# A change to a kernel

A Trainium2 kernel in raw Bass. Each change is traced through the code before it is run; then its result is given, and at the end why.

## The inputs

From the reference program:

~~~python
kernel_name = 'mk_recurrent_d1_jaxref_r8_073b31'
_drawn_inputs = setup_inputs
def setup_inputs(seed: int=0):
    np.random.seed(seed)
    _w = jnp.asarray
    def _L0_attn_setup():
        import jax, jax.numpy as jnp
        import numpy as np
        D_MODEL = 256
        NHEAD = 16
        LN_EPS = 1e-05
        key = jax.random.key(seed)
        ks = jax.random.split(key, 6)
        scale = 1.0 / np.sqrt(D_MODEL)
        return {'x': jax.random.normal(ks[0], (4, 512, D_MODEL), dtype=jnp.float32), 'Wq': jax.random.normal(ks[1], (D_MODEL, D_MODEL), dtype=jnp.float32) * scale, 'Wv': jax.random.normal(ks[2], (D_MODEL, D_MODEL), dtype=jnp.float32) * scale, 'Wg': jax.random.normal(ks[3], (D_MODEL, D_MODEL), dtype=jnp.float32) * scale, 'Wo': jax.random.normal(ks[4], (D_MODEL, D_MODEL), dtype=jnp.float32) * scale, 'beta': jnp.full((NHEAD,), -0.2, dtype=jnp.float32), 'ln_g': jnp.ones((D_MODEL,), dtype=jnp.float32), 'ln_b': jnp.zeros((D_MODEL,), dtype=jnp.float32)}
    _L0_attn_in = _L0_attn_setup()
    def _L0_ffn_setup():
        import jax, jax.numpy as jnp
        import numpy as np
        NUM_EXPERTS = 8
        TOP_K = 2
        key = jax.random.key(seed)
        ks = jax.random.split(key, 5)
        B, L, D, H = (2, 256, 256, 512)
        return {'layer_input': jax.random.normal(ks[0], (B, L, D), jnp.float32), 'router_weight': jax.random.normal(ks[1], (NUM_EXPERTS, D), jnp.float32) * 0.02, 'w_in': jax.random.normal(ks[2], (NUM_EXPERTS, 2 * H, D), jnp.float32) * 0.02, 'w_out': jax.random.normal(ks[3], (NUM_EXPERTS, D, H), jnp.float32) * 0.02, 'bias': jax.random.normal(ks[4], (D,), jnp.float32) * 0.02}
    _L0_ffn_in = _L0_ffn_setup()
    _d = {'L0_attn_x': _L0_attn_in['x'], 'L0_attn_Wq': _L0_attn_in['Wq'], 'L0_attn_Wv': _L0_attn_in['Wv'], 'L0_attn_Wg': _L0_attn_in['Wg'], 'L0_attn_Wo': _L0_attn_in['Wo'], 'L0_attn_beta': _L0_attn_in['beta'], 'L0_attn_ln_g': _L0_attn_in['ln_g'], 'L0_attn_ln_b': _L0_attn_in['ln_b'], 'L0_ffn_router_weight': _L0_ffn_in['router_weight'], 'L0_ffn_w_in': _L0_ffn_in['w_in'], 'L0_ffn_w_out': _L0_ffn_in['w_out'], 'L0_ffn_bias': _L0_ffn_in['bias']}
    _x0 = _d['L0_attn_x']
    _d['L0_attn_x'] = jax.random.normal(jax.random.fold_in(jax.random.key(seed), 1), (8, 512, 256), dtype=_x0.dtype)
    del _x0
    return _d
def setup_inputs(seed=0):
    import zlib
    import numpy as np
    out = dict(_drawn_inputs(seed))
    spreads = {'L0_attn_beta': (-0.20000000298023224, 0.6),
     'L0_attn_ln_g': (1.0, 0.6),
     'L0_attn_ln_b': (0.0, 0.8)}
    factors = {'L0_attn_Wq': 6.976,
     'L0_attn_Wv': 6.883,
     'L0_attn_Wg': 7.312,
     'L0_attn_Wo': 6.877,
     'L0_ffn_router_weight': 8.0,
     'L0_ffn_w_in': 8.0,
     'L0_ffn_w_out': 8.0,
     'L0_ffn_bias': 37.82}
    for name, (base, spread) in spreads.items():
        noise = np.random.default_rng([zlib.crc32(name.encode()), seed]).standard_normal(out[name].shape)
        drawn = base * np.exp(spread * noise) if base else spread * noise
        out[name] = jnp.asarray(drawn.astype(out[name].dtype))
    for name, factor in factors.items():
        out[name] = (out[name] * factor).astype(out[name].dtype)
    return out
~~~

## The kernel

This version passes the check below. Parts that the changes do not touch are left out, as marked.

~~~python
from contextlib import ExitStack
import numpy as np
import concourse.bass as bass
from concourse import mybir
F32, F16, I32 = mybir.dt.float32, mybir.dt.float16, mybir.dt.int32
ALU, ACT, AX = mybir.AluOpType, mybir.ActivationFunctionType, mybir.AxisListType
P = 128
B, S, D = 8, 512, 256
T = B * S
NT = T // P
KD = D // P
TPC = S // P
CH = B
NH = 16
E, HID, TOPK = 8, 512, 2
KH = HID // P
BLOCK = 256
SB = BLOCK // P
PAIRS = TOPK * T // BLOCK
SINGLES = E - 1
BLOCKS = PAIRS + SINGLES
UNIT_ROWS = P
LIST = PAIRS + E
REGION = T + BLOCK
SLOTS = E * REGION + BLOCK
META = 4
ROW = D + META
EW = KD * 2 * HID + KH * D
W_CHUNKS = CH - 2
PIECES = 4
PIECE = E * EW // (W_CHUNKS * PIECES)
STAGES = 4
X_EARLY = 7
AHEAD = 4
GROUPS = 2
GT = NT // GROUPS
GC = CH // GROUPS
WSCALE = 16.0
EPS = 1e-5
MASKED = -3.0e38
ROWS_OUT = T + P
N_SCATTERS = TOPK * NT
SCATTERS_FIRST = 14
SCATTERS_IN = (9, 9, 8, 8, 8, 8, 0, 0)
POOL_ADDS = (1, 3, 5)
def repeat(eng, peeled, end, stride, body):
    for i in range(0, peeled, stride):
        body(i)
    with eng.Fori(peeled, end - stride + 1, stride) as i:
        body(i)
def units(b):
    return SB if not isinstance(b, int) or b < PAIRS else 1
def units_before(b, i):
    if not isinstance(b, int):
        return b if i == 0 else b - 1
    return sum(units(a) for a in range(i, b, 2))
def units_upto(b, i):
    if not isinstance(b, int):
        return b + 2 if i == 0 else b + 1
    return sum(units(a) for a in range(i, b + 1, 2))
def scatters_other(b, i):
    if not isinstance(b, int):
        return b if i == 0 else b + 1
    return sum(units(a) for a in range(1 - i, b, 2))
def build(nc, x, wq, wv, wg, wo, beta, ln_g, ln_b, router, w_exp, bias, out):
    ctx = ExitStack()
    with ctx:
        def sb(name, shape, dt=F32):
            return ctx.enter_context(nc.sbuf_tensor(name, shape, dt))
        def sem(name):
            return ctx.enter_context(nc.semaphore(name))
        slots_dram = nc.dram_tensor("slots_dram", (SLOTS, ROW), F32).ap()
        y_dram = nc.dram_tensor("y_dram", (ROWS_OUT, D), F32).ap()
# ... lines 74 to 77 left out
        rows_raw = sb("rows_raw", [P, NT * ROW])
# ... lines 79 to 82 left out
        WORK = 5 * KD * S + STAGES * PIECE
# ... lines 84 to 114 left out
        ys = [part(rows_raw, SB * D).rearrange("p (s d) -> p s d", d=D) for _ in range(2)]
        is_first, gate_c, dest_f = [[part(rows_raw, SB) for _ in range(2)] for _ in range(3)]
        dest = [part(rows_raw, SB).bitcast(I32) for _ in range(2)]
        one_in = part(rows_raw, SINGLES * META).rearrange("p (n r) -> p n r", r=META)
        one_first, one_gate = [part(rows_raw, SINGLES) for _ in range(2)]
        one_dest = part(rows_raw, SINGLES).bitcast(I32)
# ... lines 121 to 123 left out
        res = [part(w_raw, TPC * D).rearrange("p (t d) -> p t d", t=TPC) for _ in range(CH)]
# ... lines 125 to 169 left out
        blk_e = sb("blk_e", [P, BLOCKS])
        blk_off = sb("blk_off", [1, BLOCKS], I32)
        blk_row = sb("blk_row", [1, BLOCKS], I32)
        pos_i = [sb(f"pos_i{c}", [P, NT], I32) for c in range(TOPK)]
        bankA, bankB, bankC, bankD = [
            ctx.enter_context(nc.psum_tensor(f"bank{n}", [P, 2, 512], F32)) for n in "ABCD"]
        AB = [bankA, bankB]
# ... lines 177 to 179 left out
        def silu_ps(c):
            return (bankA, bankB, bankC, bankD)[c % 4]
        def gt_ps(i):
            return AB[i][:, 0, :].rearrange("p (m n) -> p m n", m=KH)
        def flat(a):
            return a.rearrange("p m n -> p (m n)")
        x_loaded = [sem(f"x_loaded{i}") for i in range(2)]
# ... lines 187 to 189 left out
        consts, pool_step = sem("consts"), sem("pool_step")
# ... lines 191 to 207 left out
        x_early_loaded, x_late_loaded = sem("x_early_loaded"), sem("x_late_loaded")
        slot_loaded = [sem(f"slot_loaded{i}") for i in range(2)]
        meta_loaded, xt_loaded = [[sem(f"{n}{i}") for i in range(2)] for n in ("meta_loaded", "xt_loaded")]
        slot_hi_ready, slot_lo_ready, h_ps, y_ps, y_sb = map(
            sem, ("slot_hi_ready", "slot_lo_ready", "h_ps", "y_ps", "y_sb"))
        sil_ready, g_ready, g_hi_ready, g_split = map(
            sem, ("sil_ready", "g_ready", "g_hi_ready", "g_split"))
        one_h_ps, one_sil, one_g, one_gt_ps, one_g_hi, one_split = map(
            sem, ("one_h_ps", "one_sil", "one_g", "one_gt_ps", "one_g_hi", "one_split"))
        meta_ready, one_meta_loaded, one_meta_ready, dest_ready = map(
            sem, ("meta_ready", "one_meta_loaded", "one_meta_ready", "dest_ready"))
        y_scattered = [sem(f"y_scattered{i}") for i in range(2)]
        y_loaded = [sem(f"y_loaded{c}") for c in range(CH)]
        moe_silu, gated, dve_added, pool_added = map(sem, ("moe_silu", "gated", "dve_added", "pool_added"))
# ... lines 222 to 229 left out
        def _(sp):
# ... lines 231 to 259 left out
            sp.wait_ge(pads_filled, 16 * (E + 1))
            sp.wait_ge(rows_scattered, 16 * N_SCATTERS)
            def load_slots(b, i):
                row = sp.value_load(blk_row[0:1, bass.ds(b, 1)], min_val=0, max_val=E * REGION // P)
                sp.dma_start(slot_in[i][:, 0:units(b), :], slots_v[:, bass.ds(row, units(b)), 0:D])\
                  .then_inc(slot_loaded[i], 16)
            def load_meta(b, i):
                if not isinstance(b, int) or b >= 2:
                    sp.wait_ge(meta_ready, b - 1)
                row = sp.value_load(blk_row[0:1, bass.ds(b, 1)], min_val=0, max_val=E * REGION // P)
                sp.dma_start(meta_in[i], slots_v[:, bass.ds(row, SB), D:ROW]).then_inc(meta_loaded[i], 16)
            def transpose_slots(b, i):
                sp.wait_ge(slot_lo_ready, b + 1)
                if isinstance(b, int) and b >= PAIRS + 2:
                    sp.wait_ge(one_h_ps, b - PAIRS - 1)
                elif not isinstance(b, int) or b >= 2:
                    sp.wait_ge(h_ps, b * 2 - 2)
                if not isinstance(b, int) or 2 <= b < BLOCKS - 2:
                    load_slots(b + 2, i)
                for s in range(units(b)):
                    sp.dma_start_transpose(xT[i][:, :, s * P:s * P + P],
                                           split16[i][:, s, :, :].rearrange("p h d -> p (h d)"))\
                      .then_inc(xt_loaded[i], 16)
# ... lines 283 to 289 left out
                load_meta(b, b)
            def next_slots(b, i):
                transpose_slots(b, i)
                if not isinstance(b, int) or 3 <= b < PAIRS + 1:
                    load_meta(b - 1, 1 - i)
            def two(b):
                next_slots(b, 0)
                next_slots(b + 1, 1)
                for c in range(b - 2, min(b, X_EARLY)) if isinstance(b, int) and b >= 2 else ():
                    if c == 0:
                        sp.wait_ge(w_lo_ready, W_CHUNKS * PIECES)
                        sp.wait_ge(o_ps, CH)
                    tiles = slice(c * TPC, (c + 1) * TPC)
                    sp.dma_start(x_early[:, tiles, :].rearrange("p t d -> p (t d)"), x_again[:, c, :])\
                      .then_inc(x_early_loaded, 16)
                for n in range(b - 2, min(b, SINGLES)) if isinstance(b, int) else ():
                    row = sp.value_load(blk_row[0:1, PAIRS + n:PAIRS + n + 1], min_val=0,
                                        max_val=E * REGION // P)
                    sp.dma_start(one_in[:, n:n + 1, :], slots_v[:, bass.ds(row, 1), D:ROW])\
                      .then_inc(one_meta_loaded, 16)
            for b in range(2, X_EARLY + 3, 2):
                two(b)
            with sp.Fori(X_EARLY + 3, PAIRS - 3, 2) as b:
                two(b)
            for b in range(PAIRS - 2, BLOCKS):
                next_slots(b, b % 2)
            sp.wait_ge(y_ps, BLOCKS)
            sp.dma_start(flat(x_late), x_again[:, X_EARLY, :]).then_inc(x_late_loaded, 16)
            for i in range(2):
                sp.wait_ge(y_scattered[i], 16 * units_before(BLOCKS, i))
# ... lines 320 to 330 left out
        def _(pool):
# ... lines 332 to 398 left out
                done = end
            n_meta = n[0]
            def meta(b, i, first):
                pool.wait_ge(meta_loaded[i], b * 8 + 16 if i == 0 else b * 8 + 8)
                if not first:
                    pool.wait_ge(y_sb, b - 1)
                e_b = blk_e[:, bass.ds(b, 1)].to_broadcast([P, SB])
                pool.tensor_tensor(is_first[i][:, :], meta_in[i][:, :, 0], e_b, ALU.subtract)\
                    .then_inc(pool_step, 1)
                pool.wait_ge(pool_step, b * 3 + n_meta + 1)
                pool.tensor_tensor(spare[:, i:i + 1], spare[:, 6:7], spare[:, 6:7], ALU.add)
                pool.tensor_scalar(is_first[i][:, :], is_first[i][:, :], 0.0, None, ALU.is_equal)\
                    .then_inc(pool_step, 1)
                pool.wait_ge(pool_step, b * 3 + n_meta + 2)
                pool.tensor_tensor(gate_c[i][:, :], meta_in[i][:, :, 1], is_first[i][:, :], ALU.mult)\
                    .then_inc(pool_step, 1)
                pool.wait_ge(pool_step, b * 3 + n_meta + 3)
                pool.tensor_tensor(gate_c[i][:, :], gate_c[i][:, :], meta_in[i][:, :, 2], ALU.add)
                pool.tensor_copy(dest_f[i][:, :], meta_in[i][:, :, 3]).then_inc(meta_ready, 1)
            def meta_ones():
                pool.wait_ge(one_meta_loaded, 16 * SINGLES)
                before = n_meta + 3 * PAIRS
                pool.tensor_tensor(one_first, one_in[:, :, 0], blk_e[:, PAIRS:BLOCKS], ALU.subtract)\
                    .then_inc(pool_step, 1)
                pool.wait_ge(pool_step, before + 1)
                pool.tensor_scalar(one_first, one_first, 0.0, None, ALU.is_equal).then_inc(pool_step, 1)
                pool.wait_ge(pool_step, before + 2)
                pool.tensor_tensor(one_gate, one_in[:, :, 1], one_first, ALU.mult).then_inc(pool_step, 1)
                pool.wait_ge(pool_step, before + 3)
                pool.tensor_tensor(one_gate, one_gate, one_in[:, :, 2], ALU.add)
                pool.tensor_copy(one_dest, one_in[:, :, 3]).then_inc(one_meta_ready, 1)
            def scatter_y(b, i, first=False):
                ones = isinstance(b, int) and b >= PAIRS
                pool.wait_ge(y_sb, b + 1)
                if first:
                    pool.wait_ge(y_started, 16 * (NT // (2 * TPC) + 1))
                else:
                    pool.wait_ge(y_scattered[1 - i], 16 * scatters_other(b, i))
                if not ones:
                    pool.wait_ge(meta_ready, b + 1)
                    if not isinstance(b, int) or b >= 2:
                        pool.wait_ge(y_scattered[i], 16 * units_before(b, i))
                    pool.tensor_tensor(spare[:, 2 + i:3 + i], spare[:, 6:7], spare[:, 6:7], ALU.add)
                    pool.tensor_copy(dest[i][:, :], dest_f[i][:, :]).then_inc(dest_ready, 1)
                    pool.wait_ge(dest_ready, b + 1)
                    pool.tensor_tensor(behind_cast[:, i:i + 1], spare[:, 6:7], spare[:, 6:7], ALU.add)
                for s in range(units(b)):
                    to = one_dest[:, b - PAIRS:b - PAIRS + 1] if ones else dest[i][:, s:s + 1]
                    pool.indirect_dma_start(
                        out=y_dram, out_offset=bass.IndirectOffsetOnAxis(to, 0),
                        in_=ys[i][:, s, :], in_offset=None, bounds_check=ROWS_OUT - 1,
                        oob_is_err=True, compute_op=ALU.add).then_inc(y_scattered[i], 16)
            pool.wait_ge(rows_scattered, 16 * N_SCATTERS)
            meta(0, 0, True)
            meta(1, 1, True)
            scatter_y(0, 0, True)
            with pool.Fori(2, PAIRS - 1, 2) as b:
                meta(b, 0, False)
                scatter_y(b - 1, 1)
                meta(b + 1, 1, False)
                scatter_y(b, 0)
            meta_ones()
            scatter_y(PAIRS - 1, 1)
            pool.wait_ge(one_meta_ready, 1)
            for b in range(PAIRS, BLOCKS):
                scatter_y(b, b % 2)
            for c in POOL_ADDS:
                pool.wait_ge(x_early_loaded, 16 * X_EARLY)
                pool.wait_ge(gated, c + 1)
                pool.tensor_tensor(flat(res[c]), flat(res[c]), flat(x_of(c)), ALU.add).then_inc(pool_added, 1)
        @block.scalar
        def _(act):
            act.dma_start(rt_st[:, :, :], router).then_inc(rt_loaded, 16)
# ... lines 472 to 528 left out
            def keep_s(c):
                act.wait_ge(o_ps, c)
                act.activation(s_all[:, bass.ds(c * TPC - TPC, TPC), :].rearrange("p t d -> p (t d)"),
                               bankC[:, :, :].rearrange("p a b -> p (a b)"), ACT.Copy,
                               scale=1.0 / WSCALE).then_inc(s_ready, 1)
            def recur(c, convert=True, last=False):
                later = not isinstance(c, int) or c >= 1
                if last:
                    act.wait_ge(rows_scattered, 16 * N_SCATTERS)
                    high_slots(0, 0)
                    high_slots(1, 1)
                if later:
                    affine(c)
                    split_p(c)
                act.wait_ge(g_ps, c + 1)
                if later:
                    act.wait_ge(p_ready, KD * c)
                act.activation(gate, bankC[:, :, :], ACT.Silu, scale=1.0 / WSCALE).then_inc(gate_ready, 1)
                for i in range(PIECES if convert else 0):
                    convert_w(c, i)
                act.wait_ge(y_rstd, c + 1)
                if later:
                    act.wait_ge(zt_ps, c)
                for j in range(TPC):
                    last = act.activation(z[:, j, :], bankD[:, j // 2, j % 2 * D:j % 2 * D + D],
                                          ACT.Identity, bias=stat[0][:, 2, j:j + 1],
                                          scale=stat[0][:, 1, j:j + 1])
                last.then_inc(z_ready, 1)
                if later:
                    keep_s(c)
            def high_slots(b, i):
                act.wait_ge(slot_loaded[i], b * 8 + 16 if i == 0 else b * 8 + 8)
                if not isinstance(b, int) or b >= 2:
                    act.wait_ge(xt_loaded[i], 16 * units_before(b, i))
                act.activation(split16[i][:, 0:units(b), 0, :], slot_in[i][:, 0:units(b), :], ACT.Copy)\
                   .then_inc(slot_hi_ready, 1)
            def half(b, i, j, before):
                n = units(b) * P
                act.wait_ge(h_ps, b * 2 + j + 1)
                if before >= 1:
                    act.wait_ge(g_ready, b * 2 - 1 + j)
                act.activation(sil[j][:, :, 0:n], AB[j][:, :, 0:n], ACT.Silu,
                               scale=1.0 / WSCALE).then_inc(sil_ready, 1)
                act.wait_ge(g_ready, b * 2 + j + 1)
                if before >= 2:
                    act.wait_ge(y_ps, b - 1)
                act.activation(g_hi[i][:, 2 * j:2 * j + 2, 0:n], g32[j][:, :, 0:n], ACT.Copy)\
                   .then_inc(g_hi_ready, 1)
            def halves(b, i, before):
                half(b, i, 0, before)
                if not isinstance(b, int) or b + 2 < BLOCKS:
                    high_slots(b + 2, i)
                half(b, i, 1, before)
# ... lines 582 to 590 left out
            half(1, 1, 1, 1)
            high_slots(3, 1)
            keep_s(CH)
            with act.Fori(2, PAIRS - 3, 2) as b:
                halves(b, 0, 2)
                halves(b + 1, 1, 2)
            for b in range(PAIRS - 2, PAIRS):
                halves(b, b % 2, 2)
            for n in range(SINGLES):
                b, i = PAIRS + n, (PAIRS + n) % 2
                act.wait_ge(one_h_ps, n + 1)
                if n < 2:
                    act.wait_ge(g_ready, 2 * PAIRS - 1 + n)
                else:
                    act.wait_ge(one_g, n - 1)
                act.activation(flat(sil[i]), AB[i][:, 0, :], ACT.Silu, scale=1.0 / WSCALE).then_inc(one_sil, 1)
                if n < SINGLES - 2:
                    high_slots(b + 2, i)
                act.wait_ge(one_gt_ps, n + 1)
                act.wait_ge(y_ps, b - 1)
                act.activation(g_hi[i][:, :, 0:P], gt_ps(i), ACT.Copy).then_inc(one_g_hi, 1)
            for c in range(CH):
                act.wait_ge(y_loaded[c], 16)
                if c - 4 in POOL_ADDS:
                    act.wait_ge(gated, c - 3)
# ... lines 616 to 619 left out
        def _(dve):
# ... lines 621 to 772 left out
            def recur(c, convert=True, final=False):
                states, _, _, _ = early_buffers
                later = not isinstance(c, int) or c >= 1
                dve.wait_ge(v_ps, c + 1)
                if later:
                    dve.wait_ge(yt_ps, c)
                for m in range(KD):
                    last = dve.tensor_tensor_scan(states[:, m, :], cols[:, 3, m:m + 1].to_broadcast([P, S]),
                                                  bankA[:, m, :], 0.0, ALU.mult, ALU.add)
                last.then_inc(states_ready, 1)
                if not later:
                    count(1)
                    count_blocks()
                for i in range(PIECES if convert else 0):
                    dve.wait_ge(w_hi_ready, (c - 1) * PIECES + (i + 1))
                    piece = bass.ds(((c - 1) * PIECES + i) * PIECE, PIECE)
                    dve.scalar_tensor_tensor(w_lo[:, piece], wst[:, i % STAGES, :], WSCALE, w_hi[:, piece],
                                             ALU.mult, ALU.subtract).then_inc(w_lo_ready, 1)
                dve.wait_ge(q_ps, c + 1)
                dve.wait_ge(states_ready, c + 1)
                dve.scalar_tensor_tensor(states, bankB[:, :, :], 1.0 / WSCALE ** 2, states,
                                         ALU.mult, ALU.mult).then_inc(prod_ready, 1)
                if final:
                    dve.wait_ge(rows_scattered, 16 * N_SCATTERS)
                    low_slots(0, 0)
                    low_slots(1, 1)
                if later:
                    times_gate(c)
                    low_p(c)
                else:
                    place(1)
                dve.wait_ge(yt_ps, c + 1)
                if later:
                    dve.wait_ge(y_var, c)
                else:
                    dve.wait_ge(x_var, CH)
                for j in range(TPC):
                    last = dve.bn_stats(bn[0][:, j, :], bankD[:, j // 2, j % 2 * D:j % 2 * D + D])
                last.then_inc(ybn_done, 1)
                dve.wait_ge(ybn_done, c + 1)
                if later:
                    dve.wait_ge(y_rstd, c)
                dve.memset(spare[:, 4:5], 0.0)
                for j in range(TPC):
                    last = dve.bn_aggr(mv[0][:, j, :], bn[0][:, j, :])
                last.then_inc(yaggr_done, 1)
                dve.wait_ge(yaggr_done, c + 1)
                dve.wait_ge(z_ready, c) if later else dve.wait_ge(x_norm, CH)
                dve.tensor_scalar(stat[0][:, 2, :], mv[0][:, :, 0], -1.0, None, ALU.mult)
                dve.tensor_scalar(stat[0][:, 0, :], mv[0][:, :, 1], EPS, None, ALU.add).then_inc(y_var, 1)
                if isinstance(c, int) and c == 1:
                    list_blocks()
# ... lines 825 to 837 left out
            def low_slots(b, i):
                dve.wait_ge(slot_hi_ready, b + 1)
                dve.tensor_tensor(split16[i][:, 0:units(b), 1, :], slot_in[i][:, 0:units(b), :],
                                  split16[i][:, 0:units(b), 0, :], ALU.subtract).then_inc(slot_lo_ready, 1)
# ... lines 842 to 845 left out
            recur(CH - 1, False, final=True)
            def half(b, i, j):
                n = units(b) * P
                dve.wait_ge(sil_ready, b * 2 + j + 1)
                dve.scalar_tensor_tensor(g32[j][:, :, 0:n], sil[j][:, :, 0:n], 1.0 / WSCALE,
                                         AB[j][:, :, BLOCK:BLOCK + n],
                                         ALU.mult, ALU.mult).then_inc(g_ready, 1)
                dve.wait_ge(g_hi_ready, b * 2 + j + 1)
                dve.tensor_tensor(g_lo[i][:, 2 * j:2 * j + 2, 0:n], g32[j][:, :, 0:n],
                                  g_hi[i][:, 2 * j:2 * j + 2, 0:n], ALU.subtract).then_inc(g_split, 1)
            def gate_y(b, i, first):
                dve.wait_ge(y_ps, b + 1)
                ones = isinstance(b, int) and b >= PAIRS
                if ones:
                    dve.wait_ge(one_meta_ready, 1)
                else:
                    dve.wait_ge(meta_ready, b + 1)
                if not first:
                    dve.wait_ge(y_scattered[i], 16 * units_before(b, i))
                gates = one_gate[:, b - PAIRS:b - PAIRS + 1] if ones else gate_c[i]
                for s in range(units(b)):
                    last = dve.tensor_scalar(ys[i][:, s, :], bankD[:, i, s * D:s * D + D],
                                             gates[:, s:s + 1], None, ALU.mult)
                last.then_inc(y_sb, 1)
            def halves(b, i):
                half(b, i, 0)
                if not isinstance(b, int) or b + 2 < BLOCKS:
                    low_slots(b + 2, i)
                half(b, i, 1)
# ... lines 875 to 880 left out
            half(1, 1, 1)
            low_slots(3, 1)
            gate_y(0, 0, True)
            with dve.Fori(2, PAIRS - 3, 2) as b:
                halves(b, 0)
                gate_y(b - 1, 1, False)
                halves(b + 1, 1)
                gate_y(b, 0, False)
            for b in range(PAIRS - 2, PAIRS):
                halves(b, b % 2)
                gate_y(b - 1, (b - 1) % 2, False)
            for n in range(SINGLES):
                b, i = PAIRS + n, (PAIRS + n) % 2
                dve.wait_ge(one_sil, n + 1)
                if n >= 2:
                    dve.wait_ge(one_gt_ps, n - 1)
                dve.scalar_tensor_tensor(flat(g32[i]), flat(sil[i]), 1.0 / WSCALE, AB[i][:, 1, :],
                                         ALU.mult, ALU.mult).then_inc(one_g, 1)
                if n < SINGLES - 2:
                    low_slots(b + 2, i)
                gate_y(b - 1, 1 - i, False)
                dve.wait_ge(one_g_hi, n + 1)
                dve.tensor_tensor(g_lo[i][:, :, 0:P], gt_ps(i), g_hi[i][:, :, 0:P], ALU.subtract)\
                   .then_inc(one_split, 1)
            gate_y(BLOCKS - 1, (BLOCKS - 1) % 2, False)
            def finish(c):
                dve.wait_ge(moe_silu, c + 1)
                dve.wait_ge(s_ready, CH)
# ... lines 909 to 924 left out
        def _(pe):
            def three(out_ap, pairs, hi_l, lo_l, hi_r, lo_r):
                todo = [(a(k), b(k)) for k in pairs for a, b in ((hi_l, hi_r), (hi_l, lo_r), (lo_l, hi_r))]
                for n, (lhsT, rhs) in enumerate(todo):
                    last = pe.matmul(out_ap, lhsT, rhs, start=(n == 0), stop=(n == len(todo) - 1))
                return last
# ... lines 931 to 996 left out
            def recur(c, last=False):
                states, _, _, _ = early_buffers
                later = not isinstance(c, int) or c >= 1
                if later:
                    pe.wait_ge(prod_ready, c)
                project(bankB, 0, c).then_inc(q_ps, 1)
                if later:
                    transpose_z(c)
                if not isinstance(c, int) or c >= 2:
                    pe.wait_ge(s_ready, c - 1)
                if later:
                    project(bankC, 2, c).then_inc(g_ps, 1)
                pe.wait_ge(prod_ready, c + 1)
                if later:
                    pe.wait_ge(w_ready, KD * c)
                for j in range(TPC):
                    for m in range(KD):
                        y_t = pe.transpose(bankD[:, j // 2, j % 2 * D + m * P:j % 2 * D + m * P + P],
                                            states[:, m, j * P:j * P + P], ident32[:, :])
                y_t.then_inc(yt_ps, 1)
                if not last:
                    pe.wait_ge(states_ready, c + 1)
                    project(bankA, 1, c + 1).then_inc(v_ps, 1)
                if later:
                    pe.wait_ge(gate_ready, c + 1)
                    project_out(c)
            project(bankA, 1, 0).then_inc(v_ps, 1)
            count_ranks(1)
            repeat(pe, 1, CH - 1, 1, recur)
            recur(CH - 1, last=True)
            def weights_at(b):
                return pe.value_load(blk_off[0:1, bass.ds(b, 1)], min_val=0, max_val=(E - 1) * EW)
            def slots_here(b, i):
                pe.wait_ge(xt_loaded[i], 16 * units_upto(b, i))
            def hidden(b, i, j, off, first):
                if not first:
                    pe.wait_ge(g_ready, b * 2 - 1 + j)
                for m in (2 * j, 2 * j + 1):
                    for half in range(2):
                        col = half * HID + m * P
                        last = three(AB[j][:, m % 2, half * BLOCK:half * BLOCK + units(b) * P], range(KD),
                                     lambda k: w_hi[:, bass.ds(off + (k * 2 * HID + col), P)],
                                     lambda k: w_lo[:, bass.ds(off + (k * 2 * HID + col), P)],
                                     lambda k: xT[i][:, k, 0:units(b) * P],
                                     lambda k: xT[i][:, KD + k, 0:units(b) * P])
                last.then_inc(h_ps, 1)
            def outputs(b, i, off, first):
                if isinstance(b, int) and b >= PAIRS:
                    pe.wait_ge(one_split, b - PAIRS + 1)
                else:
                    pe.wait_ge(g_split, b * 2 + 2)
                if first:
                    pe.wait_ge(w_ready, KD * CH)
                else:
                    pe.wait_ge(y_sb, b - 1)
                for s in range(units(b)):
                    last = three(bankD[:, i, s * D:s * D + D], range(KH),
                                 lambda k: g_hi[i][:, k, s * P:s * P + P],
                                 lambda k: g_lo[i][:, k, s * P:s * P + P],
                                 lambda k: w_hi[:, bass.ds(off + (KD * 2 * HID + k * D), D)],
                                 lambda k: w_lo[:, bass.ds(off + (KD * 2 * HID + k * D), D)])
                last.then_inc(y_ps, 1)
            def one_block(b, i):
                off = weights_at(b)
                slots_here(b, i)
                hidden(b, i, 0, off, False)
                hidden(b, i, 1, off, False)
                outputs(b - 1, 1 - i, weights_at(b - 1), False)
# ... lines 1065 to 1075 left out
                outputs(0, 0, weights_at(0), True)
                project_out(CH)
            first_blocks()
            with pe.Fori(2, PAIRS - 3, 2) as b:
                one_block(b, 0)
                one_block(b + 1, 1)
            for b in range(PAIRS - 2, PAIRS):
                one_block(b, b % 2)
            def row_hidden(n, i, off):
                if n < 2:
                    pe.wait_ge(g_ready, 2 * PAIRS - 1 + n)
                else:
                    pe.wait_ge(one_split, n - 1)
                for half in range(2):
                    last = three(AB[i][:, half, :], range(KD),
                                 lambda k: xT[i][:, k, 0:P],
                                 lambda k: xT[i][:, KD + k, 0:P],
                                 lambda k: w_hi[:, bass.ds(off + (k * 2 * HID + half * HID), HID)],
                                 lambda k: w_lo[:, bass.ds(off + (k * 2 * HID + half * HID), HID)])
                last.then_inc(one_h_ps, 1)
            def transpose_g(n, i):
                pe.wait_ge(one_g, n + 1)
                for k in range(KH):
                    last = pe.transpose(gt_ps(i)[:, k, :], flat(g32[i])[:, k * P:k * P + P], ident32[:, :])
                last.then_inc(one_gt_ps, 1)
            off_before, off = weights_at(PAIRS - 1), weights_at(PAIRS)
            for n in range(SINGLES):
                b, i = PAIRS + n, (PAIRS + n) % 2
                slots_here(b, i)
                row_hidden(n, i, off)
                outputs(b - 1, 1 - i, off_before, False)
                off_before = off
                if n < SINGLES - 1:
                    off = weights_at(b + 1)
                transpose_g(n, i)
            outputs(BLOCKS - 1, (BLOCKS - 1) % 2, off_before, False)
_OUT_SHAPE = (B, S, D)
def kernel(L0_attn_x, L0_attn_Wq, L0_attn_Wv, L0_attn_Wg, L0_attn_Wo, L0_attn_beta, L0_attn_ln_g,
           L0_attn_ln_b, L0_ffn_router_weight, L0_ffn_w_in, L0_ffn_w_out, L0_ffn_bias):
# ... lines 1115 to 1135 left out
    args = [nc.dram_tensor(k, v.shape, mybir.dt.from_np(v.dtype), kind="ExternalInput").ap()
            for k, v in arrays.items()]
    out = nc.dram_tensor("out", (T, D), F32, kind="ExternalOutput").ap()
# ... lines 1139 to 1142 left out
~~~

## The check

Each version is built for the chip and then run in the instruction-level simulator with its race detector on. The run must end, and the outputs must be finite and agree with the reference within bounds. A version can fail by a data race, a semaphore race, a deadlock, NaN or inf, wrong values, a read of memory that it has not written, or a refusal by the build. The simulator fills memory that was never written with NaN and refuses most reads of bytes that still belong to an earlier tile. The race detector takes semaphore waits and drains, with what follows from them, as order. Queue order serves between TensorE's matmuls and transposes, except in the row-tile case below; on another engine it does not order a compute instruction's write after an earlier compute instruction's read, whatever the distance. It also counts as data races, when nothing orders them, two engines on one PSUM bank and 32-partition quadrant, reads included; two matmuls from different row tiles of one tiling mode into one bank and quadrant; and two Pool instructions in which different Q7 cores both read or both write the same 16 partitions, the cores being counted from each operand's start partition. A wait on an engine's compute instruction covers its earlier compute instructions. Most reads of SBUF or PSUM bytes last written under another tensor's name are refused, padding included.

## Change 1, to the kernel above

~~~diff
--- before.py
+++ after.py
@@ -19,6 +19,9 @@
 PAIRS = TOPK * T // BLOCK
 SINGLES = E - 1
 BLOCKS = PAIRS + SINGLES
+LATE_PAIRS = 4
+FIRST_ONE = PAIRS - LATE_PAIRS
+PAST_ONES = FIRST_ONE + SINGLES
 UNIT_ROWS = P
 LIST = PAIRS + E
 REGION = T + BLOCK
@@ -48,8 +51,22 @@
         body(i)
     with eng.Fori(peeled, end - stride + 1, stride) as i:
         body(i)
+def is_one(b):
+    return isinstance(b, int) and FIRST_ONE <= b < PAST_ONES
 def units(b):
-    return SB if not isinstance(b, int) or b < PAIRS else 1
+    return 1 if is_one(b) else SB
+def pair_no(b):
+    return b - SINGLES if isinstance(b, int) and b >= PAST_ONES else b
+def listed(b):
+    return PAIRS + b - FIRST_ONE if is_one(b) else pair_no(b)
+def pair_two_back(b):
+    if isinstance(b, int) and b in (PAST_ONES, PAST_ONES + 1):
+        return FIRST_ONE - 1 - (FIRST_ONE - 1 - b) % 2
+    return b - 2
+def metas_upto(b, i):
+    if not isinstance(b, int):
+        return (b * 8 + 16) if i == 0 else (b * 8 + 8)
+    return 16 * sum(not is_one(a) for a in range(i, b + 1, 2))
 def units_before(b, i):
     if not isinstance(b, int):
         return b if i == 0 else b - 1
@@ -180,7 +197,7 @@
         def silu_ps(c):
             return (bankA, bankB, bankC, bankD)[c % 4]
         def gt_ps(i):
-            return AB[i][:, 0, :].rearrange("p (m n) -> p m n", m=KH)
+            return bankC[:, i, :].rearrange("p (m n) -> p m n", m=KH)
         def flat(a):
             return a.rearrange("p m n -> p (m n)")
         x_loaded = [sem(f"x_loaded{i}") for i in range(2)]
@@ -260,20 +277,22 @@
             sp.wait_ge(pads_filled, 16 * (E + 1))
             sp.wait_ge(rows_scattered, 16 * N_SCATTERS)
             def load_slots(b, i):
-                row = sp.value_load(blk_row[0:1, bass.ds(b, 1)], min_val=0, max_val=E * REGION // P)
+                row = sp.value_load(blk_row[0:1, bass.ds(listed(b), 1)], min_val=0, max_val=E * REGION // P)
                 sp.dma_start(slot_in[i][:, 0:units(b), :], slots_v[:, bass.ds(row, units(b)), 0:D])\
                   .then_inc(slot_loaded[i], 16)
             def load_meta(b, i):
                 if not isinstance(b, int) or b >= 2:
-                    sp.wait_ge(meta_ready, b - 1)
-                row = sp.value_load(blk_row[0:1, bass.ds(b, 1)], min_val=0, max_val=E * REGION // P)
+                    sp.wait_ge(meta_ready, pair_no(pair_two_back(b)) + 1)
+                row = sp.value_load(blk_row[0:1, bass.ds(listed(b), 1)], min_val=0, max_val=E * REGION // P)
                 sp.dma_start(meta_in[i], slots_v[:, bass.ds(row, SB), D:ROW]).then_inc(meta_loaded[i], 16)
             def transpose_slots(b, i):
                 sp.wait_ge(slot_lo_ready, b + 1)
-                if isinstance(b, int) and b >= PAIRS + 2:
-                    sp.wait_ge(one_h_ps, b - PAIRS - 1)
-                elif not isinstance(b, int) or b >= 2:
+                if not isinstance(b, int):
                     sp.wait_ge(h_ps, b * 2 - 2)
+                elif is_one(b - 2):
+                    sp.wait_ge(one_h_ps, b - 1 - FIRST_ONE)
+                elif b >= 2:
+                    sp.wait_ge(h_ps, pair_no(b - 2) * 2 + 2)
                 if not isinstance(b, int) or 2 <= b < BLOCKS - 2:
                     load_slots(b + 2, i)
                 for s in range(units(b)):
@@ -290,7 +309,7 @@
                 load_meta(b, b)
             def next_slots(b, i):
                 transpose_slots(b, i)
-                if not isinstance(b, int) or 3 <= b < PAIRS + 1:
+                if not isinstance(b, int) or b >= 3 and not is_one(b - 1):
                     load_meta(b - 1, 1 - i)
             def two(b):
                 next_slots(b, 0)
@@ -309,10 +328,11 @@
                       .then_inc(one_meta_loaded, 16)
             for b in range(2, X_EARLY + 3, 2):
                 two(b)
-            with sp.Fori(X_EARLY + 3, PAIRS - 3, 2) as b:
+            with sp.Fori(X_EARLY + 3, FIRST_ONE - 3, 2) as b:
                 two(b)
-            for b in range(PAIRS - 2, BLOCKS):
+            for b in range(FIRST_ONE - 2, BLOCKS):
                 next_slots(b, b % 2)
+            load_meta(BLOCKS - 1, (BLOCKS - 1) % 2)
             sp.wait_ge(y_ps, BLOCKS)
             sp.dma_start(flat(x_late), x_again[:, X_EARLY, :]).then_inc(x_late_loaded, 16)
             for i in range(2):
@@ -399,25 +419,26 @@
                 done = end
             n_meta = n[0]
             def meta(b, i, first):
-                pool.wait_ge(meta_loaded[i], b * 8 + 16 if i == 0 else b * 8 + 8)
+                pool.wait_ge(meta_loaded[i], metas_upto(b, i))
                 if not first:
-                    pool.wait_ge(y_sb, b - 1)
-                e_b = blk_e[:, bass.ds(b, 1)].to_broadcast([P, SB])
+                    pool.wait_ge(y_sb, pair_two_back(b) + 1)
+                steps = n_meta + (b - SINGLES + 1 if isinstance(b, int) and b >= PAST_ONES else b) * 3
+                e_b = blk_e[:, bass.ds(listed(b), 1)].to_broadcast([P, SB])
                 pool.tensor_tensor(is_first[i][:, :], meta_in[i][:, :, 0], e_b, ALU.subtract)\
                     .then_inc(pool_step, 1)
-                pool.wait_ge(pool_step, b * 3 + n_meta + 1)
+                pool.wait_ge(pool_step, steps + 1)
                 pool.tensor_tensor(spare[:, i:i + 1], spare[:, 6:7], spare[:, 6:7], ALU.add)
                 pool.tensor_scalar(is_first[i][:, :], is_first[i][:, :], 0.0, None, ALU.is_equal)\
                     .then_inc(pool_step, 1)
-                pool.wait_ge(pool_step, b * 3 + n_meta + 2)
+                pool.wait_ge(pool_step, steps + 2)
                 pool.tensor_tensor(gate_c[i][:, :], meta_in[i][:, :, 1], is_first[i][:, :], ALU.mult)\
                     .then_inc(pool_step, 1)
-                pool.wait_ge(pool_step, b * 3 + n_meta + 3)
+                pool.wait_ge(pool_step, steps + 3)
                 pool.tensor_tensor(gate_c[i][:, :], gate_c[i][:, :], meta_in[i][:, :, 2], ALU.add)
                 pool.tensor_copy(dest_f[i][:, :], meta_in[i][:, :, 3]).then_inc(meta_ready, 1)
             def meta_ones():
                 pool.wait_ge(one_meta_loaded, 16 * SINGLES)
-                before = n_meta + 3 * PAIRS
+                before = n_meta + 3 * FIRST_ONE
                 pool.tensor_tensor(one_first, one_in[:, :, 0], blk_e[:, PAIRS:BLOCKS], ALU.subtract)\
                     .then_inc(pool_step, 1)
                 pool.wait_ge(pool_step, before + 1)
@@ -428,40 +449,43 @@
                 pool.tensor_tensor(one_gate, one_gate, one_in[:, :, 2], ALU.add)
                 pool.tensor_copy(one_dest, one_in[:, :, 3]).then_inc(one_meta_ready, 1)
             def scatter_y(b, i, first=False):
-                ones = isinstance(b, int) and b >= PAIRS
+                ones = is_one(b)
                 pool.wait_ge(y_sb, b + 1)
                 if first:
                     pool.wait_ge(y_started, 16 * (NT // (2 * TPC) + 1))
                 else:
                     pool.wait_ge(y_scattered[1 - i], 16 * scatters_other(b, i))
                 if not ones:
-                    pool.wait_ge(meta_ready, b + 1)
+                    pool.wait_ge(meta_ready, pair_no(b) + 1)
                     if not isinstance(b, int) or b >= 2:
                         pool.wait_ge(y_scattered[i], 16 * units_before(b, i))
                     pool.tensor_tensor(spare[:, 2 + i:3 + i], spare[:, 6:7], spare[:, 6:7], ALU.add)
                     pool.tensor_copy(dest[i][:, :], dest_f[i][:, :]).then_inc(dest_ready, 1)
-                    pool.wait_ge(dest_ready, b + 1)
+                    pool.wait_ge(dest_ready, pair_no(b) + 1)
                     pool.tensor_tensor(behind_cast[:, i:i + 1], spare[:, 6:7], spare[:, 6:7], ALU.add)
                 for s in range(units(b)):
-                    to = one_dest[:, b - PAIRS:b - PAIRS + 1] if ones else dest[i][:, s:s + 1]
+                    to = one_dest[:, b - FIRST_ONE:b - FIRST_ONE + 1] if ones else dest[i][:, s:s + 1]
                     pool.indirect_dma_start(
                         out=y_dram, out_offset=bass.IndirectOffsetOnAxis(to, 0),
-                        in_=ys[i][:, s, :], in_offset=None, bounds_check=ROWS_OUT - 1,
+                        in_=ys[i][:, (b - FIRST_ONE) // 2 % 2 if ones else s, :], in_offset=None,
+                        bounds_check=ROWS_OUT - 1,
                         oob_is_err=True, compute_op=ALU.add).then_inc(y_scattered[i], 16)
             pool.wait_ge(rows_scattered, 16 * N_SCATTERS)
             meta(0, 0, True)
             meta(1, 1, True)
             scatter_y(0, 0, True)
-            with pool.Fori(2, PAIRS - 1, 2) as b:
+            with pool.Fori(2, FIRST_ONE - 1, 2) as b:
                 meta(b, 0, False)
                 scatter_y(b - 1, 1)
                 meta(b + 1, 1, False)
                 scatter_y(b, 0)
             meta_ones()
-            scatter_y(PAIRS - 1, 1)
+            scatter_y(FIRST_ONE - 1, 1)
             pool.wait_ge(one_meta_ready, 1)
-            for b in range(PAIRS, BLOCKS):
+            for b in range(FIRST_ONE, BLOCKS):
                 scatter_y(b, b % 2)
+                if PAST_ONES <= b + 2 < BLOCKS:
+                    meta(b + 2, b % 2, False)
             for c in POOL_ADDS:
                 pool.wait_ge(x_early_loaded, 16 * X_EARLY)
                 pool.wait_ge(gated, c + 1)
@@ -564,12 +588,15 @@
                    .then_inc(slot_hi_ready, 1)
             def half(b, i, j, before):
                 n = units(b) * P
-                act.wait_ge(h_ps, b * 2 + j + 1)
-                if before >= 1:
-                    act.wait_ge(g_ready, b * 2 - 1 + j)
+                q = pair_no(b) * 2 + j
+                act.wait_ge(h_ps, q + 1)
+                if isinstance(b, int) and b == PAST_ONES:
+                    act.wait_ge(one_g, SINGLES)
+                elif before >= 1:
+                    act.wait_ge(g_ready, q - 1)
                 act.activation(sil[j][:, :, 0:n], AB[j][:, :, 0:n], ACT.Silu,
                                scale=1.0 / WSCALE).then_inc(sil_ready, 1)
-                act.wait_ge(g_ready, b * 2 + j + 1)
+                act.wait_ge(g_ready, q + 1)
                 if before >= 2:
                     act.wait_ge(y_ps, b - 1)
                 act.activation(g_hi[i][:, 2 * j:2 * j + 2, 0:n], g32[j][:, :, 0:n], ACT.Copy)\
@@ -591,24 +618,25 @@
             half(1, 1, 1, 1)
             high_slots(3, 1)
             keep_s(CH)
-            with act.Fori(2, PAIRS - 3, 2) as b:
+            with act.Fori(2, FIRST_ONE - 3, 2) as b:
                 halves(b, 0, 2)
                 halves(b + 1, 1, 2)
-            for b in range(PAIRS - 2, PAIRS):
+            for b in range(FIRST_ONE - 2, FIRST_ONE):
                 halves(b, b % 2, 2)
             for n in range(SINGLES):
-                b, i = PAIRS + n, (PAIRS + n) % 2
+                b, i = FIRST_ONE + n, (FIRST_ONE + n) % 2
                 act.wait_ge(one_h_ps, n + 1)
                 if n < 2:
-                    act.wait_ge(g_ready, 2 * PAIRS - 1 + n)
+                    act.wait_ge(g_ready, 2 * FIRST_ONE - 1 + n)
                 else:
                     act.wait_ge(one_g, n - 1)
                 act.activation(flat(sil[i]), AB[i][:, 0, :], ACT.Silu, scale=1.0 / WSCALE).then_inc(one_sil, 1)
-                if n < SINGLES - 2:
-                    high_slots(b + 2, i)
+                high_slots(b + 2, i)
                 act.wait_ge(one_gt_ps, n + 1)
                 act.wait_ge(y_ps, b - 1)
                 act.activation(g_hi[i][:, :, 0:P], gt_ps(i), ACT.Copy).then_inc(one_g_hi, 1)
+            for b in range(PAST_ONES, BLOCKS):
+                halves(b, b % 2, 2)
             for c in range(CH):
                 act.wait_ge(y_loaded[c], 16)
                 if c - 4 in POOL_ADDS:
@@ -846,26 +874,30 @@
             recur(CH - 1, False, final=True)
             def half(b, i, j):
                 n = units(b) * P
-                dve.wait_ge(sil_ready, b * 2 + j + 1)
+                q = pair_no(b) * 2 + j
+                dve.wait_ge(sil_ready, q + 1)
+                if isinstance(b, int) and b == PAST_ONES:
+                    dve.wait_ge(one_gt_ps, SINGLES)
                 dve.scalar_tensor_tensor(g32[j][:, :, 0:n], sil[j][:, :, 0:n], 1.0 / WSCALE,
                                          AB[j][:, :, BLOCK:BLOCK + n],
                                          ALU.mult, ALU.mult).then_inc(g_ready, 1)
-                dve.wait_ge(g_hi_ready, b * 2 + j + 1)
+                dve.wait_ge(g_hi_ready, q + 1)
                 dve.tensor_tensor(g_lo[i][:, 2 * j:2 * j + 2, 0:n], g32[j][:, :, 0:n],
                                   g_hi[i][:, 2 * j:2 * j + 2, 0:n], ALU.subtract).then_inc(g_split, 1)
             def gate_y(b, i, first):
                 dve.wait_ge(y_ps, b + 1)
-                ones = isinstance(b, int) and b >= PAIRS
+                ones = is_one(b)
+                n = b - FIRST_ONE if ones else 0
                 if ones:
                     dve.wait_ge(one_meta_ready, 1)
                 else:
-                    dve.wait_ge(meta_ready, b + 1)
+                    dve.wait_ge(meta_ready, pair_no(b) + 1)
                 if not first:
-                    dve.wait_ge(y_scattered[i], 16 * units_before(b, i))
-                gates = one_gate[:, b - PAIRS:b - PAIRS + 1] if ones else gate_c[i]
+                    dve.wait_ge(y_scattered[i], 16 * units_before(b - 2 if n >= 2 else b, i))
+                gates = one_gate[:, n:n + 1] if ones else gate_c[i]
                 for s in range(units(b)):
-                    last = dve.tensor_scalar(ys[i][:, s, :], bankD[:, i, s * D:s * D + D],
-                                             gates[:, s:s + 1], None, ALU.mult)
+                    last = dve.tensor_scalar(ys[i][:, n // 2 % 2 if ones else s, :],
+                                             bankD[:, i, s * D:s * D + D], gates[:, s:s + 1], None, ALU.mult)
                 last.then_inc(y_sb, 1)
             def halves(b, i):
                 half(b, i, 0)
@@ -881,27 +913,29 @@
             half(1, 1, 1)
             low_slots(3, 1)
             gate_y(0, 0, True)
-            with dve.Fori(2, PAIRS - 3, 2) as b:
+            with dve.Fori(2, FIRST_ONE - 3, 2) as b:
                 halves(b, 0)
                 gate_y(b - 1, 1, False)
                 halves(b + 1, 1)
                 gate_y(b, 0, False)
-            for b in range(PAIRS - 2, PAIRS):
+            for b in range(FIRST_ONE - 2, FIRST_ONE):
                 halves(b, b % 2)
                 gate_y(b - 1, (b - 1) % 2, False)
             for n in range(SINGLES):
-                b, i = PAIRS + n, (PAIRS + n) % 2
+                b, i = FIRST_ONE + n, (FIRST_ONE + n) % 2
                 dve.wait_ge(one_sil, n + 1)
                 if n >= 2:
                     dve.wait_ge(one_gt_ps, n - 1)
                 dve.scalar_tensor_tensor(flat(g32[i]), flat(sil[i]), 1.0 / WSCALE, AB[i][:, 1, :],
                                          ALU.mult, ALU.mult).then_inc(one_g, 1)
-                if n < SINGLES - 2:
-                    low_slots(b + 2, i)
+                low_slots(b + 2, i)
                 gate_y(b - 1, 1 - i, False)
                 dve.wait_ge(one_g_hi, n + 1)
                 dve.tensor_tensor(g_lo[i][:, :, 0:P], gt_ps(i), g_hi[i][:, :, 0:P], ALU.subtract)\
                    .then_inc(one_split, 1)
+            for b in range(PAST_ONES, BLOCKS):
+                halves(b, b % 2)
+                gate_y(b - 1, (b - 1) % 2, False)
             gate_y(BLOCKS - 1, (BLOCKS - 1) % 2, False)
             def finish(c):
                 dve.wait_ge(moe_silu, c + 1)
@@ -1025,12 +1059,14 @@
             repeat(pe, 1, CH - 1, 1, recur)
             recur(CH - 1, last=True)
             def weights_at(b):
-                return pe.value_load(blk_off[0:1, bass.ds(b, 1)], min_val=0, max_val=(E - 1) * EW)
+                return pe.value_load(blk_off[0:1, bass.ds(listed(b), 1)], min_val=0, max_val=(E - 1) * EW)
             def slots_here(b, i):
                 pe.wait_ge(xt_loaded[i], 16 * units_upto(b, i))
             def hidden(b, i, j, off, first):
-                if not first:
-                    pe.wait_ge(g_ready, b * 2 - 1 + j)
+                if isinstance(b, int) and b == PAST_ONES:
+                    pe.wait_ge(one_g, SINGLES - (FIRST_ONE + SINGLES - 1 - j) % 2)
+                elif not first:
+                    pe.wait_ge(g_ready, pair_no(b) * 2 - 1 + j)
                 for m in (2 * j, 2 * j + 1):
                     for half in range(2):
                         col = half * HID + m * P
@@ -1041,10 +1077,10 @@
                                      lambda k: xT[i][:, KD + k, 0:units(b) * P])
                 last.then_inc(h_ps, 1)
             def outputs(b, i, off, first):
-                if isinstance(b, int) and b >= PAIRS:
-                    pe.wait_ge(one_split, b - PAIRS + 1)
+                if is_one(b):
+                    pe.wait_ge(one_split, b - FIRST_ONE + 1)
                 else:
-                    pe.wait_ge(g_split, b * 2 + 2)
+                    pe.wait_ge(g_split, pair_no(b) * 2 + 2)
                 if first:
                     pe.wait_ge(w_ready, KD * CH)
                 else:
@@ -1076,16 +1112,16 @@
                 outputs(0, 0, weights_at(0), True)
                 project_out(CH)
             first_blocks()
-            with pe.Fori(2, PAIRS - 3, 2) as b:
+            with pe.Fori(2, FIRST_ONE - 3, 2) as b:
                 one_block(b, 0)
                 one_block(b + 1, 1)
-            for b in range(PAIRS - 2, PAIRS):
+            for b in range(FIRST_ONE - 2, FIRST_ONE):
                 one_block(b, b % 2)
             def row_hidden(n, i, off):
                 if n < 2:
-                    pe.wait_ge(g_ready, 2 * PAIRS - 1 + n)
+                    pe.wait_ge(g_ready, 2 * FIRST_ONE - 1 + n)
                 else:
-                    pe.wait_ge(one_split, n - 1)
+                    pe.wait_ge(one_g, n - 1)
                 for half in range(2):
                     last = three(AB[i][:, half, :], range(KD),
                                  lambda k: xT[i][:, k, 0:P],
@@ -1095,12 +1131,14 @@
                 last.then_inc(one_h_ps, 1)
             def transpose_g(n, i):
                 pe.wait_ge(one_g, n + 1)
+                if n >= 2:
+                    pe.wait_ge(one_split, n - 1)
                 for k in range(KH):
                     last = pe.transpose(gt_ps(i)[:, k, :], flat(g32[i])[:, k * P:k * P + P], ident32[:, :])
                 last.then_inc(one_gt_ps, 1)
-            off_before, off = weights_at(PAIRS - 1), weights_at(PAIRS)
+            off_before, off = weights_at(FIRST_ONE - 1), weights_at(FIRST_ONE)
             for n in range(SINGLES):
-                b, i = PAIRS + n, (PAIRS + n) % 2
+                b, i = FIRST_ONE + n, (FIRST_ONE + n) % 2
                 slots_here(b, i)
                 row_hidden(n, i, off)
                 outputs(b - 1, 1 - i, off_before, False)
@@ -1108,7 +1146,9 @@
                 if n < SINGLES - 1:
                     off = weights_at(b + 1)
                 transpose_g(n, i)
-            outputs(BLOCKS - 1, (BLOCKS - 1) % 2, off_before, False)
+            for b in range(PAST_ONES, BLOCKS):
+                one_block(b, b % 2)
+            outputs(BLOCKS - 1, (BLOCKS - 1) % 2, weights_at(BLOCKS - 1), False)
 _OUT_SHAPE = (B, S, D)
 def kernel(L0_attn_x, L0_attn_Wq, L0_attn_Wv, L0_attn_Wg, L0_attn_Wo, L0_attn_beta, L0_attn_ln_g,
            L0_attn_ln_b, L0_ffn_router_weight, L0_ffn_w_in, L0_ffn_w_out, L0_ffn_bias):
~~~

### Trace

Step 1. The diff, in order.
- Constants: PAIRS=32, SINGLES=7, BLOCKS=39, FIRST_ONE=28, PAST_ONES=35. Singles become blocks 28..34; blocks 35..38 are pairs 28..31.
- Helpers `is_one`, `pair_no`, `listed`, `pair_two_back`, `metas_upto`; `units` follows.
- `gt_ps(i)` moves from AB[i] bank 0 to bankC[:, i].
- SP: list index, `load_meta` wait, `transpose_slots` waits, loop bounds, a last `load_meta(38)`.
- Pool: `meta` waits and step counts, `meta_ones` base, `scatter_y` indices, alternating `ys` halves, metas after scatters.
- ACT: `half` counts by pair number, `one_g` wait at 35, four trailing `halves`.
- DVE: the same, `one_gt_ps` wait at 35, `gate_y` with an earlier scatter count.
- PE: `weights_at`, `hidden`, `outputs` counts; `row_hidden` waits `one_g`; `transpose_g` waits `one_split`; trailing `one_block`s.

Step 2. Loop coverage. SP peels `two` at 2, 4, 6, 8, then `Fori(10, 25, 2)` runs 10..24 and covers block 25; the tail starts at 26. PE, ACT and DVE `Fori(2, 25, 2)` cover 2..25, tails from 26. Pool `Fori(2, 27, 2)` covers metas to 27 and scatters to 26; `scatter_y(27, 1)` follows. No block is lost. With a loop register the helpers fall to their dynamic branches, since `isinstance` is tested first; `pair_two_back` gives b-2. `listed` visits entries 0..27, 32..38, 28..31, each once. Closed.

Step 3. SP at the seams. `transpose_slots(28)` waits h_ps 54 (block 26), 30 waits one_h_ps 1 (block 28), 35 waits 6 (block 33), 36 waits 7, 37 waits h_ps 28*2+2=58 (block 35). Each names the last reader of that xT[i]. slot_loaded counts one DMA per block: `b * 8 + 8` at 35 is 288 = 18*16, for odd blocks 1..35. `units_before` supplies the mixed transpose counts. Closed.

Step 4. Metas: can a reload overrun a reader? `load_meta(35)` runs in `next_slots(36)`; `pair_two_back(35)` = 27-(-8)%2 = 27, so it waits meta_ready 28, which is meta(27), the last user of meta_in[1]. For 36 it gives 26. For 37, pair_no(35)+1 = 29. `load_meta(38)` waits 30. `metas_upto(35, 1)` = 16*(14+1) = 240, matching the loads. pool_step: pairs give 84, `meta_ones` 3 more, and block 35 starts at (35-7+1)*3 = 87. It agrees. gate_c[1] at meta(35) waits y_sb 28, gate_y(27). At meta(37), y_sb 36. dest_f[1] at meta(37) follows scatter 35, whose cast was waited through dest_ready 29. Closed.

Step 5. Does moving `gt_ps` to bankC meet old users of bankC? ACT's `keep_s(CH)` reads bankC before its pair loop; PE's transpose 0 waits one_g 1, which follows one_sil 1 on ACT, later than `keep_s(CH)`, so the chain orders it. Transpose n≥2 waits one_split n-1: DVE's subtract for n-2, itself behind one_g_hi, ACT's read. Each i has its own 2 KiB bank, so PE on one and ACT or DVE on the other do not collide; the Trainium skill's PSUM page makes the hazard one of bank and quadrant. ACT and DVE reads of one bank are separated by `dve.wait_ge(one_g_hi, n + 1)`. The tail's `silu_ps` use sits behind y_loaded; its remaining lines are left out. Closed so far as printed.

Step 6. Is `one_g` enough before `row_hidden` overwrites AB[i]? AB[i] now has two readers: ACT's Silu on bank 0, then DVE's multiply on bank 1, which waits one_sil. The multiply raises one_g; n=2 waits 1, the multiply of n=0. n=0 and 1 wait g_ready 55 and 56, the two halves of block 27. Closed by `pe.wait_ge(one_g, n - 1)`.

Step 7. Return to pairs at 35, i=1. AB[0] was last used by n=6, AB[1] by n=5. `hidden(35, 0)` waits 7-(34%2)=7; j=1 waits 7-(33%2)=6. Right. ACT writes sil[0] after one_g 7, covering sil[1] too. DVE writes g32[0] after one_gt_ps 7, the last PE read. g_hi[1] was read by outputs(33): `y_ps >= 34` covers it, and DVE's g_lo is behind g_hi_ready. Block 36: q=58, g_ready 57; `hidden(36, j)` waits 57+j. outputs(35) waits g_split 58. All counts follow from 56 per semaphore after block 27. Closed.

Step 8. Are the `ys` halves safe with the earlier wait? ys[0]: n=0 half 0 after scatters through 26; n=2 half 1 waits `units_before(28, 0)` = 28 scatters, through 26; n=4 half 0 waits through 28; n=6 half 1 through 30. ys[1] does likewise with n=1, 3, 5. Block 35 waits through 33 and 36 through 34, whole. Could increments of a later scatter fill an earlier threshold, the hazard of the Trainium skill's DMA page? Scatter 30 is issued only after scatter 29 has landed, and 29 only after 28, by `y_scattered[1 - i]`. So the value for 28 is full before 30 starts. Closed.

Step 9. A cycle? Pool stops in meta(35), after scatter 33, for SP's `next_slots(36)`: it needs slot_lo_ready 37, from `low_slots(36)` in DVE trip n=6, and one_h_ps 7. That trip also holds gate_y(33), after low_slots(36), whose scatter count runs only through 29, issued earlier. meta(36) needs `next_slots(37)`: low_slots(37) in `halves(35)` and h_ps 58; neither needs meta(36). gate_y(35) comes after halves(36) and needs meta(35), already free. load_meta(37) needs low_slots(38), in halves(36), and h_ps 60. load_meta(38) needs meta(36), behind scatter 34 and gate_y(34). PE outputs(34) waits one_split 7 and y_sb 33. Every wait points backwards.

Step 10. Operands. Offsets into ys, one_gate and one_dest stay in range: n is 0..6. The only new PSUM access is fp32 transposes into bankC, one bank each, read by ACT and DVE. `n_meta + ... * 3` adds an integer on the left of a loop expression; the printed lines do not settle that form, but it is ordinary arithmetic. The reordered accumulation in `y_dram` changes only fp32 rounding order.

Step 11. No fault was found. The riskiest access is DVE's write of an alternate ys half while the previous single of that parity is still being scattered, closed by `units_before(b - 2 if n >= 2 else b, i)` with the cross-parity scatter wait. Next are the bankC transposes, closed by `pe.wait_ge(one_split, n - 1)`. A pass is forecast; the residual risk lies in left-out lines.

Verdict before the run: it passes the check (chance of passing: 87 in 100).

### Result

The version passed the check. It also gave the right result on a Trainium2 chip.

## Why change 1 passed

A near version failed with a data race:

~~~text
RaceCondition: Single-core race (core 0)
READ(rows_raw) without proper synchronization with prior op WRITE(rows_raw) which is Pool instruction #476, but this READ is only synchronized with Pool instructions through #474.
Prior Instruction I-1769 :  PL TensorCopy out=[dt.float32@rows_raw_set+8218:[[8320, 128], [1, 2]]] in=[dt.float32@rows_raw_set+2059:[[8320, 128], [4, 2]]]  update:S[meta_ready]++1
Current Instruction I-1775 :  PL TensorCopy out=[dt.int32@rows_raw_set+8222:[[8320, 128], [1, 2]]] in=[dt.float32@rows_raw_set+8218:[[8320, 128], [1, 2]]]  update:S[dest_ready]++1
~~~

From that version to this one:

~~~diff
--- before.py
+++ after.py
@@ -485,6 +485,10 @@
             for b in range(FIRST_ONE, BLOCKS):
                 scatter_y(b, b % 2)
-                if PAST_ONES <= b + 3 < BLOCKS:
-                    meta(b + 3, (b + 3) % 2, False)
+                if PAST_ONES <= b + 2 < BLOCKS:
+                    meta(b + 2, b % 2, False)
+            for c in POOL_ADDS:
+                pool.wait_ge(x_early_loaded, 16 * X_EARLY)
+                pool.wait_ge(gated, c + 1)
+                pool.tensor_tensor(flat(res[c]), flat(res[c]), flat(x_of(c)), ALU.add).then_inc(pool_added, 1)
         @block.scalar
         def _(act):
~~~

The easiest break is the metadata of the pair blocks after the singles. Blocks 35 and 37 share `dest_f[1]`, and 36 and 38 share `dest_f[0]`. In this version `meta(b + 2, b % 2, False)` follows `scatter_y(b, b % 2)`. So meta(37) overwrites `dest_f[1]` only after scatter 35 has cast it, and `pool.wait_ge(dest_ready, pair_no(b) + 1)`, value 29, covers that read. Scatter 37 then waits meta_ready 31, exactly meta(37)'s increment.

The near version issued `meta(b + 3, ...)`, so meta(37) came after scatter 34 and before scatter 35. Scatter 35 waits meta_ready 29, meta(35)'s value, while the newest write of `dest_f[1]` raises 31.

The message shows a `dest_f` copy updating meta_ready (I-1769), then the cast updating dest_ready (I-1775). It names no block; 37 against 35 is the likely pair, being the first such overlap. "Only through #474" likely is the multiply covered by `pool.wait_ge(pool_step, steps + 3)`, two Pool instructions before the copy.

The deciding rule comes from the message: a Pool read needs a wait or an explicit drain covering the latest Pool write of the same bytes. Values apart, scatter 35 would there likely use block 37's destinations (not run). The near version also lacked the `POOL_ADDS` loop; the message does not concern it.

The trace in hindsight. The forecast was right. Step 4 decided it: "dest_f[1] at meta(37) follows scatter 35, whose cast was waited through dest_ready 29" is the order that the near version broke. It left unsaid that scatter 37's own wait is meta_ready 31, equal to meta(37)'s increment. Step 11 ranked the alternate `ys` halves as riskiest; the near run broke at `dest_f`.

Recounted: meta_loaded 240, pool_step 87, one_g 7 and 6, h_ps 58 and 60, 28 scatters on `y_scattered[0]` before block 28; all agree. 

The pass settles step 10's doubt about adding `n_meta` to a loop expression, and step 9's absence of a cycle on the run schedule. Step 5's end at `silu_ps` rested on left-out lines.

To carry over. When a software-pipelined loop's prefetch distance changes over double-buffered metadata, check that the refill of a parity comes after the last use of that parity, and that the reader's wait names the latest write rather than an earlier one.
